# A change to a kernel

A Trainium2 kernel in raw Bass. Each change is traced through the code before it is run; then its result is given, and at the end why.

## The inputs

From the reference program:

~~~python
kernel_name = 'mk_lm_tower_d1_tok_ids1024_r4_bb5fb0'
~~~

The reference program's inputs, by name, type and shape:

~~~text
x: int32 [8, 512]
L0_tok_level_emb: float32 [32, 256]
L0_attn_w_attn: float32 [256, 768]
L0_attn_w_proj: float32 [256, 256]
L0_ffn_w1: float32 [1024, 256]
L0_ffn_conv_w: float32 [1024, 1, 3]
L0_ffn_conv_b: float32 [1024]
L0_ffn_w2: float32 [256, 1024]
~~~

## The kernel

This version passes the check below. Parts that the changes do not touch are left out, as marked.

~~~python
from contextlib import ExitStack
import concourse.bass as bass
from concourse import mybir
ALU = mybir.AluOpType
ACT = mybir.ActivationFunctionType
AX_X = mybir.AxisListType.X
F32 = mybir.dt.float32
BF16 = mybir.dt.bfloat16
F16 = mybir.dt.float16
I32 = mybir.dt.int32
P = 128
B, T = 8, 512
D = 256
H, HD = 16, 16
L = 32
HID = 1024
TT = T // P
DC = D // P
HC = HID // P
QH = P // L
SC = H // QH
SIDE = (1, 2, 3)
EMB_SCALE = 0.15
LN_EPS = 1e-5
QMAX = 127.0
CLIP = 1e-5
ROUND = 12582912.0
LIFT = 256.0
FAR = -(2.0 ** 100)
FINITE = 3.0e38
OPEN = (40.0, 91.0, 123.0)
CLOSE = (41.0, 93.0, 125.0)
KB = len(OPEN + CLOSE) * B
C_ID, C_LEV, C_HEAD8, C_HEAD4, C_SUB1, C_SUB2 = 0, P, P + 1, P + 9, P + 13, P + 14
C_TOKEN, C_SIGN = P + 15, P + 16
C_ALL = P + 24
# ... lines 37 to 47 left out
    rows = np.arange(len(brackets) * B)
# ... lines 49 to 54 left out
def stages(i):
    return {k: not isinstance(i, int) or 0 <= i + k < B for k in range(-1, 4)}
def wait(eng, sem, value):
    if isinstance(value, int) and value <= 0:
        return
    eng.wait_ge(sem, value)
def at(t, b, *rest):
    if isinstance(b, int):
        return t[(slice(None), b) + rest]
    v = t[(slice(None), bass.ds(b, 1)) + rest]
    return v.rearrange("p o a -> p (o a)" if len(v.shape) == 3 else "p o a b -> p (o a) b")
def build(nc, x, level_emb, w_attn, w_proj, w1, conv_w, conv_b, w2, cf, ck, out):
    with ExitStack() as ctx:
        def sb(name, shape, dt):
            return ctx.enter_context(nc.sbuf_tensor(name, shape, dt))
        def sem(name):
            return ctx.enter_context(nc.semaphore(name))
        bank = [ctx.enter_context(nc.psum_tensor(f"bank{n}", [P, 512], F32)) for n in range(8)]
# ... lines 73 to 91 left out
        w2t = sb("w2t", [P, HC, D], F16)
# ... lines 93 to 112 left out
        is_token = sb("is_token", [KB, T], BF16)
# ... lines 114 to 123 left out
        h1 = sb("h1", [P, B, TT, D], F32)
# ... lines 125 to 131 left out
        x_hi = sb("x_hi", [P, TT, D], F16)
        x_lo = sb("x_lo", [P, TT, D], F16)
        xs_t = sb("xs_t", [P, 2 * DC, B, T], F16)
        hid = sb("hid", [P, 2, HC, T], F32)
        expo = [hid[:, r, 0:SC, :] for r in range(2)]
        w1_raw = hid[:, 0, SC:HC, :].rearrange("p c t -> p (c t)")
        w2_raw = hid[:, 1, SC:HC, :].rearrange("p c t -> p (c t)")
        hid_q = [y_norm[:, :, :, :].rearrange("p r t d -> p (r t d)").bitcast(F16).rearrange("p (c t) -> p c t", t=T),
                 sb("hid_q", [P, HC, T], F16)[:, :, :]]
        side = sb("side", [P, len(SIDE), T], F32)
        top = sb("top", [P, T], F32)
        ht = sb("ht", [P, 2, 5, TT], F32)
        hscale = sb("hscale", [P, T], F32)
        names = """rows_gate quantise_gate is_token step_psum w_rounded side_ready side_added low_ready exp_seen lev_side x_in ident_ready emb_in cf_in ck_in wa_in wp_in w1_in w2_in conv_in out_done
            set_up emb_done emb_stat emb_xhat xhat_tp xhat_ready qk_psum q_ready k_ready k_sb v_psum v_ready s_psum s_parts
            s_split tab_ready tab_copied emb_split lev_chain levels_ready wabs wsum_psum wscaled wq_chain wq_ready
            conv_ready
            level_psum onehot_ready count_ready absent_ready score_rows row_max_ready neg_hi_ready neg_lo_ready
            neg_psum neg_ready score_cols exp_ready clamped weighted y_psum rden_ready y_ready yt_psum yt_ready
            h1_psum h1_ready stats_ready st_chain var_ready rstd_ready xn_ready xn_max qs_chain xr_ready xq_ready
            x_hi_ready x_lo_ready xt_psum xt_ready
            p_psum tap_mid tap_left tap_right silu_ready top_ready top_psum top_col hs_chain hs_psum hs_ready
            scaled hid_rounded o_psum out_ready"""
# ... lines 155 to 157 left out
        def _(sp):
            sp.dma_start(ids[:, :], x).then_inc(s["x_in"], 16)
            sp.dma_start(emb[:, :], level_emb).then_inc(s["emb_in"], 16)
            sp.dma_start(cf_sb[:, :], cf).then_inc(s["cf_in"], 16)
            sp.dma_start(r1[3 * L:P, :], ck[0:L, :]).then_inc(s["ck_in"], 16)
            sp.dma_start(r2[0:2 * H, :], ck[L:, :]).then_inc(s["ck_in"], 16)
            sp.dma_start(wa[:, :, :], w_attn).then_inc(s["wa_in"], 16)
            sp.dma_start(w1_raw, w1).then_inc(s["w1_in"], 16)
            sp.dma_start(w2_raw, w2).then_inc(s["w2_in"], 16)
            sp.dma_start(wp[:, :, :], w_proj).then_inc(s["wp_in"], 16)
            sp.dma_start(cw[:, :, :], conv_w).then_inc(s["conv_in"], 16)
            sp.dma_start(cb[:, :], conv_b).then_inc(s["conv_in"], 16)
            with sp.Fori(0, B, 1) as b:
                sp.wait_ge(s["out_ready"], TT * b + TT)
                sp.dma_start(out[bass.ds(b, 1), :, :].rearrange("o (t p) d -> p (o t) d", p=P),
                             h1[:, bass.ds(b, 1), :, :].rearrange("p o t d -> p (o t) d")).then_inc(s["out_done"], 16)
            sp.wait_ge(s["out_done"], 16 * B)
        @block.tensor
        def _(pe):
            pe.wait_ge(s["is_token"], 2)
            nc.tensor.matmul(bank[6][0:B, :], sign_bf[:, :], is_token[:, :], start=True, stop=True).then_inc(s["step_psum"], 1)
            pe.wait_ge(s["cf_in"], 16)
            pe.wait_ge(s["emb_xhat"], 1)
            for j in range(DC):
                mm = nc.tensor.transpose(bank[7][:, j * P:(j + 1) * P], xhat[:, j * P:(j + 1) * P], ident)
            mm.then_inc(s["xhat_tp"], 1)
            pe.wait_ge(s["xhat_ready"], 1)
            pe.wait_ge(s["wa_in"], 16)
            for j in range(DC):
                for c in range(DC):
                    mm = nc.tensor.matmul(bank[0][:, j * P:(j + 1) * P], wa[:, c, j * P:(j + 1) * P],
                                          xhat_t[:, c, :], start=(c == 0), stop=(c == DC - 1))
            mm.then_inc(s["qk_psum"], 1)
            for j in range(DC):
                for c in range(DC):
                    mm = nc.tensor.matmul(bank[1][:, j * L:(j + 1) * L], wa[:, c, D + j * P:D + (j + 1) * P],
                                          xhat_t[:, c, 0:L], start=(c == 0), stop=(c == DC - 1))
            mm.then_inc(s["qk_psum"], 1)
            for c in range(DC):
                mm = nc.tensor.matmul(bank[2][:, 0:D], xhat_t[:, c, :], wa[:, c, 2 * D:3 * D],
                                      start=(c == 0), stop=(c == DC - 1))
            mm.then_inc(s["v_psum"], 1)
            pe.wait_ge(s["q_ready"], 1)
            pe.wait_ge(s["k_ready"], DC)
            for j in range(DC):
                mm = nc.tensor.matmul(bank[3][:, j * 256:(j + 1) * 256], q_t[:, j, :],
                                      k_blk[:, j, :, :].rearrange("p h l -> p (h l)"), start=True, stop=True)
            mm.then_inc(s["s_psum"], 1)
            def spread_levels(b):
                wait(pe, s["row_max_ready"], TT * b)
                pick = ident_bf[:, b:b + 1] if isinstance(b, int) else ident_bf[:, bass.ds(b, 1)]
                nc.tensor.matmul(bank[0][:, :], pick.broadcast_to([P, P]), level_rows[:, :],
                                 start=True, stop=True).then_inc(s["level_psum"], 1)
# ... lines 211 to 225 left out
            def score_cols(b, c):
                if c == 0:
                    pe.wait_ge(s["neg_ready"], b + 1)
                elif c >= 2:
                    pe.wait_ge(s["exp_ready"], SC * b + c - 1)
                o = bank[2 + (c + 1) % 2][:, :]
                nc.tensor.matmul(o, tab_rows[:, c * P:(c + 1) * P], at(onehot, b, slice(None)), start=True, stop=False)
                nc.tensor.matmul(o, head_rows[:, c * P:(c + 1) * P], neg_t[:, :],
                                 start=False, stop=True).then_inc(s["score_cols"], 1)
            def gather_values(b, r, t):
                if t == 0:
                    pe.wait_ge(s["weighted"], 2 * b + 2)
                    wait(pe, s["yt_ready"], 2 * b - 1)
                elif t == 1:
                    wait(pe, s["yt_ready"], 2 * b)
                else:
                    pe.wait_ge(s["y_ready"], TT * b + t - 1)
                w = QH * HD + QH
                for c in range(SC):
                    mm = nc.tensor.matmul(bank[4 + t % 2][:, c * w:(c + 1) * w], expo[r][:, c, t * P:(t + 1) * P],
                                          v_blk[:, c, :], start=True, stop=True)
                mm.then_inc(s["y_psum"], 1)
            def turn_y(b, r, u):
                pe.wait_ge(s["y_ready"], TT * b + 3 + u)
                for t in range(2):
                    for j in range(DC):
                        n = (t * DC + j) * P
                        mm = nc.tensor.transpose(bank[4 + u][:, n:n + P], y_norm[:, r, 2 * u + t, j * P:(j + 1) * P],
                                                 ident)
                mm.then_inc(s["yt_psum"], 1)
            def project(b, u):
                pe.wait_ge(s["yt_ready"], 2 * b + u + 1)
                wait(pe, s["xt_ready"], 2 * (b - 2) + u + 1)
                for t in range(2):
                    n = (2 * u + t) * P
                    o = bank[6 + u][:, t * D:(t + 1) * D]
                    nc.tensor.matmul(o, at(onehot, b, slice(n, n + P)), emb_tab[:, :], start=True, stop=False)
                    for j in range(DC):
                        mm = nc.tensor.matmul(o, y_t[:, u, t, j, :], wp[:, j, :], start=False, stop=(j == DC - 1))
                mm.then_inc(s["h1_psum"], 1)
            def turn_x(b, u):
                if u == 0:
                    pe.wait_ge(s["x_lo_ready"], b + 1)
                last = 2 * (b + 1) + u + 1
                wait(pe, s["h1_ready"], last if not isinstance(b, int) else min(last, 2 * B))
                view = bank[6 + u][:, :].bitcast(F16)
                for t in range(2):
                    for k in range(2 * DC):
                        part = (x_hi, x_lo)[k // DC]
                        n = (t * 2 * DC + k) * P
                        j = k % DC
                        mm = nc.tensor.transpose(view[:, n:n + P], part[:, 2 * u + t, j * P:(j + 1) * P],
                                                 ident_h[:, :])
                mm.then_inc(s["xt_psum"], 1)
            def attend(i, par):
                live = stages(i)
                if live[3]:
                    spread_levels(i + 3)
                for half in range(2):
                    for t in (2 * half, 2 * half + 1):
                        if live[1]:
                            gather_values(i + 1, 1 - par, t)
                    for c in (2 * half, 2 * half + 1):
                        if live[2]:
                            score_cols(i + 2, c)
                if live[3]:
                    score_rows(i + 3, 0)
                    score_rows(i + 3, 1)
                if live[1]:
                    turn_y(i + 1, 1 - par, 0)
                    turn_y(i + 1, 1 - par, 1)
                if live[-1]:
                    turn_x(i - 1, 0)
                    turn_x(i - 1, 1)
                for u in range(2):
                    if live[3]:
                        score_rows(i + 3, 2 + u)
                    if live[1]:
                        project(i + 1, u)
                if live[3]:
                    turn_max(i + 3)
            pe.wait_ge(s["levels_ready"], 1)
            pe.wait_ge(s["ident_ready"], 2)
            pe.wait_ge(s["low_ready"], 2)
            pe.wait_ge(s["s_split"], 5)
            attend(-3, 1)
            pe.wait_ge(s["wabs"], 2)
            pe.wait_ge(s["set_up"], 1)
            nc.tensor.matmul(bank[7][:, 0:2], ones[:, :], wsum[:, :], start=True, stop=True).then_inc(s["wsum_psum"], 1)
            attend(-2, 0)
            pe.wait_ge(s["v_ready"], 2)
            pe.wait_ge(s["wscaled"], 1)
            pe.wait_ge(s["emb_split"], 5)
            pe.wait_ge(s["wp_in"], 16)
            attend(-1, 1)
            attend(0, 0)
            with pe.Fori(1, B - 4, 2) as i:
                for k in range(2):
                    attend(i + k, 1 - k)
            attend(B - 3, 1)
            def expand(b, c):
                if c == 0:
                    pe.wait_ge(s["xt_ready"], 2 * b + 2)
                wait(pe, s["tap_right"], HC * b + c - 3)
                for j in range(DC):
                    for a in range(2):
                        mm = nc.tensor.matmul(bank[c % 4][:, :], w1t[:, j, c * P:(c + 1) * P],
                                              xs_t[:, a * DC + j, bass.ds(b, 1), :].rearrange("p o t -> p (o t)")
                                              if not isinstance(b, int) else xs_t[:, a * DC + j, b, :],
                                              start=(j == 0 and a == 0), stop=(j == DC - 1 and a == 1))
                mm.then_inc(s["p_psum"], 1)
            def turn_top(b):
                pe.wait_ge(s["top_ready"], b + 1)
                wait(pe, s["top_col"], b)
                for t in range(TT):
                    mm = nc.tensor.transpose(bank[4][:, t * P:(t + 1) * P], top[:, t * P:(t + 1) * P], ident)
                mm.then_inc(s["top_psum"], 1)
            def spread_scale(b, r):
                pe.wait_ge(s["hs_chain"], 4 * b + 4)
                wait(pe, s["hs_ready"], b)
                for t in range(TT):
                    mm = nc.tensor.matmul(bank[5][:, t * P:(t + 1) * P],
                                          ht[:, r, 3, t:t + 1].broadcast_to([P, P]), ident, start=True, stop=True)
                mm.then_inc(s["hs_psum"], 1)
            def contract(b, b_par, t):
                if t == 0:
                    pe.wait_ge(s["hid_rounded"], 4 * b + 4)
                    wait(pe, s["out_ready"], TT * b)
                o = bank[6 + t // 2][:, (t % 2) * D:(t % 2 + 1) * D]
                for c in range(HC):
                    mm = nc.tensor.matmul(o, hid_q[b_par][:, c, t * P:(t + 1) * P], w2t[:, c, :],
                                          start=(c == 0), stop=(c == HC - 1))
                mm.then_inc(s["o_psum"], 1)
            def feed(i, par, rows_left=False):
                live = stages(i)
                for c in range(HC):
                    if live[2]:
                        expand(i + 2, c)
                if live[1]:
                    turn_top(i + 1)
                if rows_left:
                    spread_scale(i + 1, 1 - par)
                    turn_x(B - 1, 0)
                    turn_x(B - 1, 1)
                    pe.wait_ge(s["xt_ready"], 2 * B)
                for t in range(TT):
                    if live[0]:
                        contract(i, par, t)
                    if t == 1 and live[1] and not rows_left:
                        spread_scale(i + 1, 1 - par)
            pe.wait_ge(s["wq_ready"], 2)
            pe.wait_ge(s["exp_ready"], SC * B)
            pe.wait_ge(s["row_max_ready"], TT * B)
            for c in range(4):
                expand(0, c)
            for t in range(TT):
                gather_values(B - 1, 1, t)
            expand(0, 4)
            expand(0, 5)
            for u in range(2):
                turn_y(B - 1, 1, u)
            for u in range(2):
                turn_x(B - 3, u)
            expand(0, 6)
            expand(0, 7)
# ... lines 391 to 398 left out
            pe.wait_ge(s["yt_ready"], 2 * B)
            turn_top(0)
            spread_scale(0, 0)
            feed(0, 0, rows_left=True)
            with pe.Fori(1, B - 4, 2) as i:
                for k in range(2):
                    feed(i + k, 1 - k)
            feed(B - 3, 1)
            feed(B - 2, 0)
            feed(B - 1, 1)
        @block.scalar
        def _(act):
            act.wait_ge(s["ck_in"], 32)
            nc.scalar.activation(tab_rows[3 * L:P, :], r1[3 * L:P, :], ACT.Copy).then_inc(s["low_ready"], 1)
            nc.scalar.activation(head_rows[:, :], r2[0:2 * H, :], ACT.Copy).then_inc(s["low_ready"], 1)
            act.wait_ge(s["xhat_tp"], 1)
            nc.scalar.activation(xhat_t[:, :, :].rearrange("p c l -> p (c l)"), bank[7][:, 0:D],
                                 ACT.Copy).then_inc(s["xhat_ready"], 1)
            act.wait_ge(s["qk_psum"], 1)
            nc.scalar.activation(q_t[:, :, :].rearrange("p c l -> p (c l)"), bank[0][:, 0:D],
                                 ACT.Copy, scale=float(HD) ** -0.5).then_inc(s["q_ready"], 1)
            act.wait_ge(s["w1_in"], 16)
            nc.scalar.activation(w1t[:, :, :].rearrange("p c d -> p (c d)"), w1_raw,
                                 ACT.Abs, accum_out=wsum[:, 0:1]).then_inc(s["wabs"], 1)
            act.wait_ge(s["w2_in"], 16)
            nc.scalar.activation(w2t[:, :, :].rearrange("p c d -> p (c d)"), w2_raw,
                                 ACT.Abs, accum_out=wsum[:, 1:2]).then_inc(s["wabs"], 1)
            def put_max(b):
                act.wait_ge(s["neg_psum"], b + 1)
                nc.scalar.activation(neg_t[:, :], bank[2][0:2 * H, 0:T // 2].bitcast(BF16),
                                     ACT.Copy).then_inc(s["neg_ready"], 1)
            def exponent(b, r, c):
                act.wait_ge(s["score_cols"], SC * b + c + 1)
                nc.scalar.activation(expo[r][:, c, :], bank[2 + (c + 1) % 2][:, :], ACT.Exp).then_inc(s["exp_ready"], 1)
            def put_yt(b, u):
                act.wait_ge(s["yt_psum"], 2 * b + u + 1)
                nc.scalar.activation(y_t[:, u, :, :, :].rearrange("p t c k -> p (t c k)"), bank[4 + u][:, :],
                                     ACT.Copy).then_inc(s["yt_ready"], 1)
            def put_h1(b, u):
                act.wait_ge(s["h1_psum"], 2 * b + u + 1)
                nc.scalar.activation(at(h1, b, slice(2 * u, 2 * u + 2), slice(None)),
                                     bank[6 + u][:, :].rearrange("p (t d) -> p t d", d=D), ACT.Copy).then_inc(s["h1_ready"], 1)
            def layer_norm(b, t):
                if t == 0:
                    act.wait_ge(s["rstd_ready"], 2 * b + 2)
                    act.sem_inc(s["rows_gate"], 1)
                nc.scalar.activation(xn[:, t, :], at(h1, b, t, slice(None)), ACT.Identity, bias=st[:, 6, t:t + 1],
                                     scale=st[:, 5, t:t + 1]).then_inc(s["xn_ready"], 1)
            def round_up(b, t):
                act.wait_ge(s["qs_chain"], 4 * b + 4)
                wait(act, s["x_hi_ready"], TT * b)
                nc.scalar.activation(xr[:, t, :], xn[:, t, :], ACT.Identity, bias=round_col[:, :],
                                     scale=st[:, 11, t:t + 1]).then_inc(s["xr_ready"], 1)
            def put_xt(b, u):
                act.wait_ge(s["xt_psum"], 2 * b + u + 1)
                lo, hi = 2 * u * P, (2 * u + 2) * P
                dst = (xs_t[:, :, b, lo:hi] if isinstance(b, int)
                       else xs_t[:, :, bass.ds(b, 1), lo:hi].rearrange("p k o t -> p k (o t)"))
                nc.scalar.activation(dst.rearrange("p k (t m) -> p t k m", m=P),
                                     bank[6 + u][:, :].bitcast(F16).rearrange("p (t k m) -> p t k m", t=2, k=2 * DC),
                                     ACT.Copy).then_inc(s["xt_ready"], 1)
            def attend(i, par):
                live = stages(i)
                if live[2]:
                    exponent(i + 2, par, 0)
                    exponent(i + 2, par, 1)
                for t in range(TT):
                    if live[0]:
                        layer_norm(i, t)
                if live[2]:
                    exponent(i + 2, par, 2)
                    exponent(i + 2, par, 3)
                for u in range(2):
                    if live[1]:
                        put_yt(i + 1, u)
                for u in range(2):
                    if live[-1]:
                        put_xt(i - 1, u)
                for t in range(TT):
                    if live[0]:
                        round_up(i, t)
                for u in range(2):
                    if live[1]:
                        put_h1(i + 1, u)
                if live[3]:
                    put_max(i + 3)
            attend(-3, 1)
            attend(-2, 0)
            act.wait_ge(s["wscaled"], 2)
            for n, v in enumerate((w1_raw, w2_raw)):
                nc.scalar.activation(v, v, ACT.Identity, bias=round_col[:, :],
                                     scale=winv[:, n:n + 1]).then_inc(s["w_rounded"], 1)
            attend(-1, 1)
            attend(0, 0)
            with act.Fori(1, B - 4, 2) as i:
                for k in range(2):
                    attend(i + k, 1 - k)
            attend(B - 3, 1)
            def left_tap(b, r, c):
                act.wait_ge(s["p_psum"], HC * b + c + 1)
                if c == SIDE[0]:
                    wait(act, s["side_added"], len(SIDE) * b)
                nc.scalar.activation(side[:, SIDE.index(c), 1:T], bank[c % 4][:, 0:T - 1], ACT.Copy,
                                     scale=cws[:, c, 0:1]).then_inc(s["side_ready"], 1)
            def middle_tap(b, r, c):
                act.wait_ge(s["p_psum"], HC * b + c + 1)
                if c % 2 == 0:
                    wait(act, s["hid_rounded"], 4 * (b - 2) + c // 2 + 1)
                nc.scalar.activation(hid[:, r, c, :], bank[c % 4][:, :], ACT.Identity, bias=cb[:, c:c + 1],
                                     scale=cws[:, c, 1:2]).then_inc(s["tap_mid"], 1)
            def taps(b, r, q):
                for c in (2 * q, 2 * q + 1):
                    if c in SIDE:
                        left_tap(b, r, c)
                    middle_tap(b, r, c)
            def silu(b, r, q):
                act.wait_ge(s["tap_right"], HC * b + 2 * q + 2)
                if any(c in SIDE for c in (2 * q, 2 * q + 1)):
                    act.wait_ge(s["side_added"], len(SIDE) * b + sum(c <= 2 * q + 1 for c in SIDE))
                v = hid[:, r, 2 * q:2 * q + 2, :].rearrange("p c t -> p (c t)")
                nc.scalar.activation(v, v, ACT.Silu).then_inc(s["silu_ready"], 1)
            def put_scale(b):
                act.wait_ge(s["hs_psum"], b + 1)
                wait(act, s["scaled"], 4 * b)
                nc.scalar.activation(hscale[:, :], bank[5][:, :], ACT.Copy).then_inc(s["hs_ready"], 1)
            def feed(i, par, rows_left=False):
                live = stages(i)
                if live[2]:
                    taps(i + 2, par, 0)
                    taps(i + 2, par, 1)
                    taps(i + 2, par, 2)
                    silu(i + 2, par, 0)
                    silu(i + 2, par, 1)
                    taps(i + 2, par, 3)
                if live[1]:
                    put_scale(i + 1)
                if live[2]:
                    silu(i + 2, par, 2)
                if rows_left:
                    put_xt(B - 1, 0)
                    put_xt(B - 1, 1)
                if live[2]:
                    silu(i + 2, par, 3)
            act.wait_ge(s["y_psum"], TT * (B - 1))
            act.wait_ge(s["wq_ready"], 2)
            act.wait_ge(s["conv_ready"], 1)
            taps(0, 0, 0)
            taps(0, 0, 1)
            for t in range(TT):
                layer_norm(B - 2, t)
            taps(0, 0, 2)
            silu(0, 0, 0)
            for u in range(2):
                put_yt(B - 1, u)
            silu(0, 0, 1)
            for u in range(2):
                put_xt(B - 3, u)
            taps(0, 0, 3)
# ... lines 557 to 584 left out
        def _(pool):
            nc.gpsimd.memset(ones[:, :], 1.0).then_inc(s["set_up"], 1)
            nc.gpsimd.memset(minus_half[:, :], -0.5).then_inc(s["set_up"], 1)
            nc.gpsimd.memset(round_col[:, :], ROUND).then_inc(s["set_up"], 1)
# ... lines 589 to 593 left out
            def weigh(b, r, q):
                pool.wait_ge(s["exp_ready"], SC * b + 2 * q + 2)
                e = expo[r][:, 2 * q:2 * q + 2, :]
                nc.gpsimd.tensor_tensor(e, e, count[:, r:r + 1, :].broadcast_to([P, 2, T]),
                                        ALU.mult).then_inc(s["weighted"], 1)
# ... lines 599 to 603 left out
            def quantise(b):
                pool.wait_ge(s["xr_ready"], TT * b + TT)
                pool.sem_inc(s["quantise_gate"], 1)
                for t in range(TT):
                    nc.gpsimd.tensor_scalar(xq[:, t, :], xr[:, t, :], -ROUND, st[:, 10, t:t + 1],
                                            ALU.add, ALU.mult).then_inc(s["xq_ready"], 1)
                for t in range(TT):
                    nc.gpsimd.tensor_scalar(x_hi[:, t, :], xr[:, t, :], -ROUND, st[:, 10, t:t + 1],
                                            ALU.add, ALU.mult).then_inc(s["x_hi_ready"], 1)
            def low_part(b):
                pool.wait_ge(s["x_hi_ready"], TT * b + TT)
                nc.gpsimd.tensor_tensor(x_lo[:, :, :], xq[:, :, :], x_hi[:, :, :],
                                        ALU.subtract).then_inc(s["x_lo_ready"], 1)
            def attend(i, par):
                live = stages(i)
                if live[-1]:
                    quantise(i - 1)
                if live[0]:
                    root(i)
                if live[2]:
                    weigh(i + 2, par, 0)
                if live[-1]:
                    low_part(i - 1)
                if live[2]:
                    weigh(i + 2, par, 1)
# ... lines 629 to 633 left out
            def add_side(b, r, c):
                n = len(SIDE) * b + SIDE.index(c) + 1
                pool.wait_ge(s["side_ready"], n)
                pool.wait_ge(s["tap_right"], HC * b + c + 1)
                nc.gpsimd.tensor_tensor(hid[:, r, c, 1:T], hid[:, r, c, 1:T], side[:, SIDE.index(c), 1:T],
                                        ALU.add).then_inc(s["side_added"], 1)
            def scale_hidden(b, r, q):
                pool.wait_ge(s["hs_ready"], b + 1)
                v = hid[:, r, 2 * q:2 * q + 2, :]
                nc.gpsimd.tensor_tensor(v, v, hscale[:, :].unsqueeze(1).broadcast_to([P, 2, T]),
                                        ALU.mult).then_inc(s["scaled"], 1)
            def feed(i, par, rows_left=False):
                live = stages(i)
                for c in SIDE[:2]:
                    if live[2]:
                        add_side(i + 2, par, c)
                if live[0]:
                    scale_hidden(i, par, 3)
                for c in SIDE[2:]:
                    if live[2]:
                        add_side(i + 2, par, c)
                if rows_left:
                    quantise(B - 1)
                    low_part(B - 1)
                if live[1]:
                    for q in range(3):
                        scale_hidden(i + 1, 1 - par, q)
            attend(B - 3, 1)
            quantise(B - 3)
            root(B - 2)
            low_part(B - 3)
# ... lines 665 to 670 left out
            for c in SIDE[1:]:
                add_side(1, 1, c)
            for q in range(3):
                scale_hidden(0, 0, q)
            feed(0, 0, rows_left=True)
            with pool.Fori(1, B - 4, 2) as i:
                for k in range(2):
                    feed(i + k, 1 - k)
            feed(B - 3, 1)
            feed(B - 2, 0)
            feed(B - 1, 1)
        @block.vector
        def _(dve):
            V = nc.vector
            dve.wait_ge(s["cf_in"], 16)
            V.tensor_copy(ident_h[:, :], ident).then_inc(s["ident_ready"], 1)
            V.tensor_copy(ident_bf[:, :], ident).then_inc(s["ident_ready"], 1)
            dve.wait_ge(s["emb_in"], 16)
            V.tensor_scalar(emb[:, :], emb[:, :], EMB_SCALE, None, ALU.mult).then_inc(s["emb_done"], 1)
            dve.wait_ge(s["emb_done"], 1)
            V.bn_stats(est[:, :], emb[:, :]).then_inc(s["emb_stat"], 1)
            dve.wait_ge(s["emb_stat"], 1)
            V.bn_aggr(emv[:, 0:2], est[:, :]).then_inc(s["emb_stat"], 1)
            dve.wait_ge(s["emb_stat"], 2)
            V.tensor_scalar(emv[:, 2:3], emv[:, 1:2], LN_EPS, None, ALU.add).then_inc(s["emb_stat"], 1)
            V.tensor_copy(sign_bf[:, :], sign).then_inc(s["is_token"], 1)
            dve.wait_ge(s["x_in"], 16)
            V.tensor_scalar(is_token[:, :], ids[:, :], token, None, ALU.is_equal).then_inc(s["is_token"], 1)
            dve.wait_ge(s["emb_stat"], 4)
            V.tensor_scalar(xhat[:, :], emb[:, :], emv[:, 0:1], emv[:, 3:4], ALU.subtract,
                            ALU.mult).then_inc(s["emb_xhat"], 1)
            V.memset(y_row, 0.0).then_inc(s["lev_chain"], 1)
            dve.wait_ge(s["step_psum"], 1)
            dve.wait_ge(s["lev_chain"], 1)
            V.tensor_tensor_scan(c_sum, bank[6][0:B, :], y_row, 0.0, ALU.add, ALU.add).then_inc(s["lev_chain"], 1)
            dve.wait_ge(s["lev_chain"], 2)
            V.tensor_scalar(y_low, c_sum, -1.0, None, ALU.mult).then_inc(s["lev_chain"], 1)
            V.tensor_scalar(y_high, c_sum, -1.0, float(L - 1), ALU.mult, ALU.add).then_inc(s["lev_chain"], 1)
            dve.wait_ge(s["lev_chain"], 4)
            V.tensor_tensor_scan(y_row, y_low, y_high, 0.0, ALU.max, ALU.min).then_inc(s["lev_chain"], 1)
            dve.wait_ge(s["set_up"], 5)
            dve.wait_ge(s["lev_chain"], 5)
            V.tensor_tensor(level_rows[0:B, :], y_row, c_sum, ALU.add).then_inc(s["levels_ready"], 1)
            def split(src, dst, n, ready, rows):
                V.tensor_copy(t1[:, 0:n], src).then_inc(ready, 1)
                dve.wait_ge(ready, 1)
                V.scalar_tensor_tensor(r1[:, 0:n], t1[:, 0:n], sub1, src, ALU.mult, ALU.add).then_inc(ready, 1)
                dve.wait_ge(ready, 2)
                V.tensor_copy(t2[:, 0:n], r1[:, 0:n]).then_inc(ready, 1)
# ... lines 720 to 748 left out
            def find_max(b, t):
                dve.wait_ge(s["score_rows"], TT * b + t + 1)
                V.tensor_reduce(row_max[:, t, :], bank[(t + 1) % 2][:, :].rearrange("p (h l) -> p h l", l=L),
                                AX_X, ALU.max).then_inc(s["row_max_ready"], 1)
# ... lines 753 to 758 left out
            def normalise(b, r, t):
                w = QH * HD + QH
                view = bank[4 + t % 2][:, 0:SC * w].rearrange("p (c w) -> p c w", w=w)
                dve.wait_ge(s["y_psum"], TT * b + t + 1)
                V.reciprocal(rden[:, t, :].rearrange("p (c j) -> p c j", j=QH),
                             view[:, :, QH * HD:]).then_inc(s["rden_ready"], 1)
                dve.wait_ge(s["rden_ready"], TT * b + t + 1)
                V.tensor_tensor(y_norm[:, r, t, :].rearrange("p (c j d) -> p c j d", j=QH, d=HD),
                                view[:, :, 0:QH * HD].rearrange("p c (j d) -> p c j d", d=HD),
                                rden[:, t, :].rearrange("p (c j) -> p c j", j=QH).unsqueeze(3).broadcast_to([P, SC, QH, HD]),
                                ALU.mult).then_inc(s["y_ready"], 1)
            def h1_tile(b, t):
                return at(h1, b, t, slice(None))
# ... lines 772 to 787 left out
            def find_amax(b):
                dve.wait_ge(s["xn_ready"], TT * b + TT)
                V.tensor_reduce(st[:, 8, :], xn[:, :, :], AX_X, ALU.max, apply_absolute_value=True).then_inc(s["xn_max"], 1)
                dve.wait_ge(s["xn_max"], b + 1)
                V.tensor_scalar(st[:, 9, :], st[:, 8, :], CLIP, None, ALU.max).then_inc(s["qs_chain"], 1)
                dve.wait_ge(s["qs_chain"], 4 * b + 1)
                V.reciprocal(st[:, 8, :], st[:, 9, :]).then_inc(s["qs_chain"], 1)
                V.tensor_scalar(st[:, 10, :], st[:, 9, :], LIFT / QMAX, None, ALU.mult).then_inc(s["qs_chain"], 1)
                dve.wait_ge(s["qs_chain"], 4 * b + 3)
                V.tensor_scalar(st[:, 11, :], st[:, 8, :], QMAX, None, ALU.mult).then_inc(s["qs_chain"], 1)
            def attend(i, par):
                live = stages(i)
                if live[0]:
                    variance(i)
                if live[1]:
                    normalise(i + 1, 1 - par, 0)
                    normalise(i + 1, 1 - par, 1)
                if live[3]:
                    mark_levels(i + 3, 1 - par)
                if live[1]:
                    normalise(i + 1, 1 - par, 2)
                    normalise(i + 1, 1 - par, 3)
                if live[3]:
                    find_max(i + 3, 0)
                    find_max(i + 3, 1)
                if live[0]:
                    find_amax(i)
                if live[3]:
                    find_max(i + 3, 2)
                    find_max(i + 3, 3)
                    negate_max(i + 3)
            attend(-3, 1)
            dve.wait_ge(s["wsum_psum"], 1)
            V.tensor_scalar(wscale[:, :], bank[7][:, 0:2], 1.0 / (D * HID), CLIP, ALU.mult, ALU.max).then_inc(s["wscaled"], 1)
# ... lines 822 to 827 left out
            for n, (v, q) in enumerate(((w1_raw, w1t), (w2_raw, w2t))):
# ... lines 829 to 831 left out
                dve.wait_ge(s["wq_chain"], n + 1)
                V.tensor_scalar(f, f, -1.0, None, ALU.max).then_inc(s["wq_ready"], 1)
            attend(-1, 1)
            attend(0, 0)
# ... lines 836 to 838 left out
            attend(B - 3, 1)
            def outer_taps(b, r, q):
                pair = (2 * q, 2 * q + 1)
                left = [c for c in range(HC) if c not in SIDE]
                for c in pair:
                    if c in left:
                        dve.wait_ge(s["tap_mid"], HC * b + c + 1)
                        V.scalar_tensor_tensor(hid[:, r, c, 1:T], bank[c % 4][:, 0:T - 1], cws[:, c, 0:1],
                                               hid[:, r, c, 1:T], ALU.mult, ALU.add).then_inc(s["tap_left"], 1)
                for c in pair:
                    if c in left:
                        dve.wait_ge(s["tap_left"], len(left) * b + left.index(c) + 1)
                    else:
                        dve.wait_ge(s["tap_mid"], HC * b + c + 1)
                    V.scalar_tensor_tensor(hid[:, r, c, 0:T - 1], bank[c % 4][:, 1:T], cws[:, c, 2:3],
                                           hid[:, r, c, 0:T - 1], ALU.mult, ALU.add).then_inc(s["tap_right"], 1)
            def find_top(b, r):
                dve.wait_ge(s["silu_ready"], 4 * b + 4)
                wait(dve, s["top_psum"], b)
                V.tensor_reduce(top[:, :], hid[:, r, :, :].rearrange("p c t -> p t c"), AX_X, ALU.max,
                                apply_absolute_value=True).then_inc(s["top_ready"], 1)
            def hidden_scale(b, r):
                dve.wait_ge(s["top_psum"], b + 1)
                V.tensor_reduce(ht[:, r, 0, :], bank[4][:, :].rearrange("p (t k) -> p t k", k=P), AX_X,
                                ALU.max).then_inc(s["top_col"], 1)
                dve.wait_ge(s["top_col"], b + 1)
                V.tensor_scalar(ht[:, r, 1, :], ht[:, r, 0, :], CLIP, None, ALU.max).then_inc(s["hs_chain"], 1)
                dve.wait_ge(s["hs_chain"], 4 * b + 1)
                V.reciprocal(ht[:, r, 2, :], ht[:, r, 1, :]).then_inc(s["hs_chain"], 1)
                V.tensor_scalar(ht[:, r, 4, :], ht[:, r, 1, :], wscale[:, 1:2], 1.0 / QMAX, ALU.mult,
                                ALU.mult).then_inc(s["hs_chain"], 1)
                dve.wait_ge(s["hs_chain"], 4 * b + 3)
                V.tensor_scalar(ht[:, r, 3, :], ht[:, r, 2, :], QMAX, None, ALU.mult).then_inc(s["hs_chain"], 1)
            def finish(b, r, t):
                dve.wait_ge(s["o_psum"], TT * b + 2 * (t // 2) + 2)
                V.scalar_tensor_tensor(h1_tile(b, t), bank[6 + t // 2][:, (t % 2) * D:(t % 2 + 1) * D],
                                       ht[:, r, 4, t:t + 1], h1_tile(b, t), ALU.mult, ALU.add).then_inc(s["out_ready"], 1)
            def round_hidden(b, r, q):
                dve.wait_ge(s["scaled"], 4 * b + q + 1)
                if q == 0:
                    wait(dve, s["o_psum"], TT * (b - 1))
                V.tensor_scalar(hid_q[r][:, 2 * q:2 * q + 2, :], hid[:, r, 2 * q:2 * q + 2, :], ROUND, ROUND,
                                ALU.add, ALU.subtract).then_inc(s["hid_rounded"], 1)
            def feed(i, par):
                live = stages(i)
                if live[2]:
                    outer_taps(i + 2, par, 0)
                    outer_taps(i + 2, par, 1)
                if live[0]:
                    round_hidden(i, par, 2)
                if live[1]:
                    find_top(i + 1, 1 - par)
                if live[0]:
                    round_hidden(i, par, 3)
                if live[1]:
                    hidden_scale(i + 1, 1 - par)
                if live[2]:
                    outer_taps(i + 2, par, 2)
                    outer_taps(i + 2, par, 3)
                if live[1]:
                    round_hidden(i + 1, 1 - par, 0)
                if live[0]:
                    for t in range(TT):
                        finish(i, par, t)
                if live[1]:
                    round_hidden(i + 1, 1 - par, 1)
            variance(B - 2)
            outer_taps(0, 0, 0)
            normalise(B - 1, 1, 0)
            normalise(B - 1, 1, 1)
            outer_taps(0, 0, 1)
            normalise(B - 1, 1, 2)
            normalise(B - 1, 1, 3)
            find_amax(B - 2)
            outer_taps(0, 0, 2)
            outer_taps(0, 0, 3)
            outer_taps(1, 1, 0)
            variance(B - 1)
            outer_taps(1, 1, 1)
            find_top(0, 0)
            find_amax(B - 1)
            hidden_scale(0, 0)
            outer_taps(1, 1, 2)
            outer_taps(1, 1, 3)
            round_hidden(0, 0, 0)
            round_hidden(0, 0, 1)
            feed(0, 0)
            with dve.Fori(1, B - 4, 2) as i:
                for k in range(2):
                    feed(i + k, 1 - k)
            feed(B - 3, 1)
            feed(B - 2, 0)
            feed(B - 1, 1)
_INS = ["x", "L0_tok_level_emb", "L0_attn_w_attn", "L0_attn_w_proj", "L0_ffn_w1", "L0_ffn_conv_w", "L0_ffn_conv_b",
        "L0_ffn_w2"]
def kernel(**inputs):
    import numpy as np
    import concourse.bacc as bacc
    from concourse.bass_utils import run_bass_kernel_spmd
    nc = bacc.Bacc("TRN2", target_bir_lowering=False, num_devices=1)
    cf, ck = constants()
    def chunks(a):
        return a.reshape(a.shape[0] // P, P, -1).transpose(1, 0, 2)
# ... lines 942 to 954 left out
    args = [nc.dram_tensor(n, a.shape, mybir.dt.from_np(a.dtype), kind="ExternalInput").ap()
            for n, a in arrays.items()]
    out = nc.dram_tensor("out_0", (B, T, D), F32, kind="ExternalOutput").ap()
# ... lines 958 to 961 left out
~~~

## The check

Each version is built for the chip and then run in the instruction-level simulator with its race detector on. The run must end, and the outputs must be finite and agree with the reference within bounds. A version can fail by a data race, a semaphore race, a deadlock, NaN or inf, wrong values, a read of memory that it has not written, or a refusal by the build. The simulator fills memory that was never written with NaN and refuses most reads of bytes that still belong to an earlier tile.

## Change 1, to the kernel above

~~~diff
--- before.py
+++ after.py
@@ -138,11 +138,12 @@
         w2_raw = hid[:, 1, SC:HC, :].rearrange("p c t -> p (c t)")
         hid_q = [y_norm[:, :, :, :].rearrange("p r t d -> p (r t d)").bitcast(F16).rearrange("p (c t) -> p c t", t=T),
                  sb("hid_q", [P, HC, T], F16)[:, :, :]]
+        o_copy = sb("o_copy", [P, TT, D], F32)
         side = sb("side", [P, len(SIDE), T], F32)
         top = sb("top", [P, T], F32)
         ht = sb("ht", [P, 2, 5, TT], F32)
         hscale = sb("hscale", [P, T], F32)
-        names = """rows_gate quantise_gate is_token step_psum w_rounded side_ready side_added low_ready exp_seen lev_side x_in ident_ready emb_in cf_in ck_in wa_in wp_in w1_in w2_in conv_in out_done
+        names = """rows_gate finish_gate o_copied top_scaled last_out quantise_gate is_token step_psum w_rounded side_ready side_added low_ready exp_seen lev_side x_in ident_ready emb_in cf_in ck_in wa_in wp_in w1_in w2_in conv_in out_done
             set_up emb_done emb_stat emb_xhat xhat_tp xhat_ready qk_psum q_ready k_ready k_sb v_psum v_ready s_psum s_parts
             s_split tab_ready tab_copied emb_split lev_chain levels_ready wabs wsum_psum wscaled wq_chain wq_ready
             conv_ready
@@ -167,11 +168,15 @@
             sp.dma_start(wp[:, :, :], w_proj).then_inc(s["wp_in"], 16)
             sp.dma_start(cw[:, :, :], conv_w).then_inc(s["conv_in"], 16)
             sp.dma_start(cb[:, :], conv_b).then_inc(s["conv_in"], 16)
-            with sp.Fori(0, B, 1) as b:
-                sp.wait_ge(s["out_ready"], TT * b + TT)
+            with sp.Fori(0, B - 1, 1) as b:
+                sp.wait_ge(s["out_ready"], b + 1)
                 sp.dma_start(out[bass.ds(b, 1), :, :].rearrange("o (t p) d -> p (o t) d", p=P),
                              h1[:, bass.ds(b, 1), :, :].rearrange("p o t d -> p (o t) d")).then_inc(s["out_done"], 16)
-            sp.wait_ge(s["out_done"], 16 * B)
+            for t in range(0, TT, 2):
+                sp.wait_ge(s["last_out"], t + 2)
+                sp.dma_start(out[B - 1, t * P:(t + 2) * P, :].rearrange("(t p) d -> p t d", p=P),
+                             h1[:, B - 1, t:t + 2, :]).then_inc(s["out_done"], 16)
+            sp.wait_ge(s["out_done"], 16 * (B + 1))
         @block.tensor
         def _(pe):
             pe.wait_ge(s["is_token"], 2)
@@ -322,7 +327,6 @@
             with pe.Fori(1, B - 4, 2) as i:
                 for k in range(2):
                     attend(i + k, 1 - k)
-            attend(B - 3, 1)
             def expand(b, c):
                 if c == 0:
                     pe.wait_ge(s["xt_ready"], 2 * b + 2)
@@ -350,12 +354,24 @@
             def contract(b, b_par, t):
                 if t == 0:
                     pe.wait_ge(s["hid_rounded"], 4 * b + 4)
-                    wait(pe, s["out_ready"], TT * b)
+                    wait(pe, s["o_copied"], TT * b)
                 o = bank[6 + t // 2][:, (t % 2) * D:(t % 2 + 1) * D]
                 for c in range(HC):
                     mm = nc.tensor.matmul(o, hid_q[b_par][:, c, t * P:(t + 1) * P], w2t[:, c, :],
                                           start=(c == 0), stop=(c == HC - 1))
                 mm.then_inc(s["o_psum"], 1)
+            def contract_last():
+                for q in range(HC // 2):
+                    pe.wait_ge(s["hid_rounded"], 4 * (B - 1) + q + 1)
+                    if q == 0:
+                        pe.wait_ge(s["o_copied"], TT * (B - 1))
+                    for t in range(TT):
+                        for c in (2 * q, 2 * q + 1):
+                            mm = nc.tensor.matmul(bank[(6, 7, 0, 1)[t]][:, 0:D],
+                                                  hid_q[(B - 1) % 2][:, c, t * P:(t + 1) * P], w2t[:, c, :],
+                                                  start=(c == 0), stop=(c == HC - 1))
+                        if q == HC // 2 - 1:
+                            mm.then_inc(s["o_psum"], 1)
             def feed(i, par, rows_left=False):
                 live = stages(i)
                 for c in range(HC):
@@ -373,11 +389,22 @@
                         contract(i, par, t)
                     if t == 1 and live[1] and not rows_left:
                         spread_scale(i + 1, 1 - par)
+            for half in range(2):
+                for t in (2 * half, 2 * half + 1):
+                    gather_values(B - 2, 0, t)
+                for c in (2 * half, 2 * half + 1):
+                    score_cols(B - 1, c)
+            for u in range(2):
+                turn_y(B - 2, 0, u)
+            for u in range(2):
+                turn_x(B - 4, u)
             pe.wait_ge(s["wq_ready"], 2)
             pe.wait_ge(s["exp_ready"], SC * B)
             pe.wait_ge(s["row_max_ready"], TT * B)
             for c in range(4):
                 expand(0, c)
+            for u in range(2):
+                project(B - 2, u)
             for t in range(TT):
                 gather_values(B - 1, 1, t)
             expand(0, 4)
@@ -405,7 +432,7 @@
                     feed(i + k, 1 - k)
             feed(B - 3, 1)
             feed(B - 2, 0)
-            feed(B - 1, 1)
+            contract_last()
         @block.scalar
         def _(act):
             act.wait_ge(s["ck_in"], 32)
@@ -482,18 +509,23 @@
                         put_h1(i + 1, u)
                 if live[3]:
                     put_max(i + 3)
-            attend(-3, 1)
-            attend(-2, 0)
-            act.wait_ge(s["wscaled"], 2)
-            for n, v in enumerate((w1_raw, w2_raw)):
+            def round_weights(n, v):
+                act.wait_ge(s["wscaled"], 2)
                 nc.scalar.activation(v, v, ACT.Identity, bias=round_col[:, :],
                                      scale=winv[:, n:n + 1]).then_inc(s["w_rounded"], 1)
+            attend(-3, 1)
+            exponent(0, 0, 0)
+            exponent(0, 0, 1)
+            round_weights(0, w1_raw)
+            exponent(0, 0, 2)
+            exponent(0, 0, 3)
+            round_weights(1, w2_raw)
+            put_max(1)
             attend(-1, 1)
             attend(0, 0)
             with act.Fori(1, B - 4, 2) as i:
                 for k in range(2):
                     attend(i + k, 1 - k)
-            attend(B - 3, 1)
             def left_tap(b, r, c):
                 act.wait_ge(s["p_psum"], HC * b + c + 1)
                 if c == SIDE[0]:
@@ -506,6 +538,11 @@
                     wait(act, s["hid_rounded"], 4 * (b - 2) + c // 2 + 1)
                 nc.scalar.activation(hid[:, r, c, :], bank[c % 4][:, :], ACT.Identity, bias=cb[:, c:c + 1],
                                      scale=cws[:, c, 1:2]).then_inc(s["tap_mid"], 1)
+            def put_o(b, r, t):
+                act.wait_ge(s["o_psum"], TT * b + 2 * (t // 2) + 2)
+                wait(act, s["out_ready"], b)
+                nc.scalar.activation(o_copy[:, t, :], bank[6 + t // 2][:, (t % 2) * D:(t % 2 + 1) * D], ACT.Copy,
+                                     scale=ht[:, r, 4, t:t + 1]).then_inc(s["o_copied"], 1)
             def taps(b, r, q):
                 for c in (2 * q, 2 * q + 1):
                     if c in SIDE:
@@ -534,16 +571,33 @@
                     put_scale(i + 1)
                 if live[2]:
                     silu(i + 2, par, 2)
+                if live[0]:
+                    for t in range(TT):
+                        put_o(i, par, t)
                 if rows_left:
                     put_xt(B - 1, 0)
                     put_xt(B - 1, 1)
                 if live[2]:
                     silu(i + 2, par, 3)
+            exponent(B - 1, 1, 0)
+            exponent(B - 1, 1, 1)
+            for t in range(TT):
+                layer_norm(B - 3, t)
+            exponent(B - 1, 1, 2)
+            exponent(B - 1, 1, 3)
+            for u in range(2):
+                put_yt(B - 2, u)
+            for u in range(2):
+                put_xt(B - 4, u)
             act.wait_ge(s["y_psum"], TT * (B - 1))
             act.wait_ge(s["wq_ready"], 2)
             act.wait_ge(s["conv_ready"], 1)
             taps(0, 0, 0)
+            for t in range(TT):
+                round_up(B - 3, t)
             taps(0, 0, 1)
+            for u in range(2):
+                put_h1(B - 2, u)
             for t in range(TT):
                 layer_norm(B - 2, t)
             taps(0, 0, 2)
@@ -642,6 +696,11 @@
                 v = hid[:, r, 2 * q:2 * q + 2, :]
                 nc.gpsimd.tensor_tensor(v, v, hscale[:, :].unsqueeze(1).broadcast_to([P, 2, T]),
                                         ALU.mult).then_inc(s["scaled"], 1)
+            def finish(b):
+                pool.wait_ge(s["o_copied"], TT * b + TT)
+                pool.sem_inc(s["finish_gate"], 1)
+                rows = at(h1, b, slice(None), slice(None))
+                nc.gpsimd.tensor_tensor(rows, rows, o_copy[:, :, :], ALU.add).then_inc(s["out_ready"], 1)
             def feed(i, par, rows_left=False):
                 live = stages(i)
                 for c in SIDE[:2]:
@@ -652,6 +711,8 @@
                 for c in SIDE[2:]:
                     if live[2]:
                         add_side(i + 2, par, c)
+                if live[-1]:
+                    finish(i - 1)
                 if rows_left:
                     quantise(B - 1)
                     low_part(B - 1)
@@ -677,8 +738,11 @@
                 for k in range(2):
                     feed(i + k, 1 - k)
             feed(B - 3, 1)
-            feed(B - 2, 0)
-            feed(B - 1, 1)
+            scale_hidden(B - 2, 0, 3)
+            finish(B - 3)
+            scale_hidden(B - 1, 1, 2)
+            scale_hidden(B - 1, 1, 3)
+            finish(B - 2)
         @block.vector
         def _(dve):
             V = nc.vector
@@ -869,10 +933,16 @@
                                 ALU.mult).then_inc(s["hs_chain"], 1)
                 dve.wait_ge(s["hs_chain"], 4 * b + 3)
                 V.tensor_scalar(ht[:, r, 3, :], ht[:, r, 2, :], QMAX, None, ALU.mult).then_inc(s["hs_chain"], 1)
-            def finish(b, r, t):
-                dve.wait_ge(s["o_psum"], TT * b + 2 * (t // 2) + 2)
-                V.scalar_tensor_tensor(h1_tile(b, t), bank[6 + t // 2][:, (t % 2) * D:(t % 2 + 1) * D],
-                                       ht[:, r, 4, t:t + 1], h1_tile(b, t), ALU.mult, ALU.add).then_inc(s["out_ready"], 1)
+            def finish_last(t):
+                r = (B - 1) % 2
+                dve.wait_ge(s["o_psum"], TT * (B - 1) + t + 1)
+                V.scalar_tensor_tensor(h1[:, B - 1, t, :], bank[(6, 7, 0, 1)[t]][:, 0:D], ht[:, r, 4, t:t + 1],
+                                       h1[:, B - 1, t, :], ALU.mult, ALU.add).then_inc(s["last_out"], 1)
+            def scale_last(q):
+                dve.wait_ge(s["hs_ready"], B)
+                v = hid[:, (B - 1) % 2, 2 * q:2 * q + 2, :]
+                V.tensor_tensor(v, v, hscale[:, :].unsqueeze(1).broadcast_to([P, 2, T]),
+                                ALU.mult).then_inc(s["scaled"], 1)
             def round_hidden(b, r, q):
                 dve.wait_ge(s["scaled"], 4 * b + q + 1)
                 if q == 0:
@@ -897,16 +967,13 @@
                     outer_taps(i + 2, par, 3)
                 if live[1]:
                     round_hidden(i + 1, 1 - par, 0)
-                if live[0]:
-                    for t in range(TT):
-                        finish(i, par, t)
                 if live[1]:
                     round_hidden(i + 1, 1 - par, 1)
+            outer_taps(0, 0, 0)
+            outer_taps(0, 0, 1)
             variance(B - 2)
-            outer_taps(0, 0, 0)
             normalise(B - 1, 1, 0)
             normalise(B - 1, 1, 1)
-            outer_taps(0, 0, 1)
             normalise(B - 1, 1, 2)
             normalise(B - 1, 1, 3)
             find_amax(B - 2)
@@ -927,8 +994,16 @@
                 for k in range(2):
                     feed(i + k, 1 - k)
             feed(B - 3, 1)
-            feed(B - 2, 0)
-            feed(B - 1, 1)
+            find_top(B - 1, 1)
+            round_hidden(B - 2, 0, 2)
+            round_hidden(B - 2, 0, 3)
+            hidden_scale(B - 1, 1)
+            scale_last(0)
+            scale_last(1)
+            for q in range(HC // 2):
+                round_hidden(B - 1, 1, q)
+            for t in range(TT):
+                finish_last(t)
 _INS = ["x", "L0_tok_level_emb", "L0_attn_w_attn", "L0_attn_w_proj", "L0_ffn_w1", "L0_ffn_conv_w", "L0_ffn_conv_b",
         "L0_ffn_w2"]
 def kernel(**inputs):
~~~

### Trace

1. The hunks, in order:
- Buffers: adds `o_copy` [P, TT, D] F32 and five semaphores: `finish_gate`, `o_copied`, `top_scaled`, `last_out` and one-per-image use of the old `out_ready`.
- SP: the loop covers images 0..6 on `out_ready` b+1. The last image goes out in two DMAs on `last_out` 2 and 4.
- PE: `attend(5)` is unrolled, and `project(6, u)` moves behind `expand(0, 0..3)`.
- PE: `contract` now waits on `o_copied`. `contract_last` uses banks 6, 7, 0, 1 and replaces `feed(7)`.
- ACT: `round_weights` is woven between exponents 0/1 and 2/3 of image 0. `attend(5)` is unrolled, with `round_up(5)` and `put_h1(6)` among the taps.
- ACT `feed`: `put_o(i, t)` stands after `silu(.., 2)` and before the `rows_left` block.
- Pool: `finish` adds `o_copy` to `h1`. The tail is unrolled, and image 7 keeps only q = 2, 3.
- DVE: `finish` is removed, `finish_last` and `scale_last` are new, `variance(6)` moves behind two `outer_taps`, and the tail is unrolled.

2. Constants: TT = 4, HC = 8, QH = 4, SC = 4, B = 8. `o_copy` adds 4*256*4 = 4096 bytes per partition. The total cannot be formed from the printed lines.

3. Early ACT change: can `round_weights(0)` block? It waits `wscaled` 2 after exponents 0 and 1. PE `score_cols(0, 2)` and `(0, 3)` need `exp_ready` 1 and 2, which those exponents give. The sum matmul waits `wabs` 2 and is issued before PE `attend(-2)`. The DVE lines around `winv` are partly left out. On the printed lines nothing in that chain needs exponent 2. `w1_raw` is `hid[:, 0, 4:8]` and `expo[0]` is `hid[:, 0, 0:4]`, so they are disjoint. No fault is visible.

4. Unrolled `attend(5)`: can `project(6)` behind `expand(0, 3)` lock?
- `project(6, u)` needs `yt_ready` 13, 14 and `xt_ready` 9, 10. ACT issues `put_yt(6)` and `put_xt(4)` before `taps(0, 0, 0)`.
- ACT `taps(0, 0, 0)` and `(0, 0, 1)` need `p_psum` 1..4, issued before `project(6)`. `put_h1(6)` follows them.
- DVE `variance(6)` comes after `outer_taps(0, 0, 1)`, which needs `tap_mid` 4 or less. Then `normalise(7, ..)` feeds `gather_values(7, 1, 2)`.
- `round_up(5)` needs `qs_chain` 24, from `find_amax(5)`, whose `xn_ready` 24 comes from `layer_norm(5)` above.
- Taps write `hid[:, 0]`, which `gather_values(6, 0, ..)` read. `act.wait_ge(s["y_psum"], TT * (B - 1))` = 28 covers it.
No cycle in this part.

5. Steady state of the new output path. `put_o(b)` waits `o_psum` 4b+2 or 4b+4 and `out_ready` b, so `o_copy` is free once `finish(b-1)` has run. `finish(b)` waits `o_copied` 4b+4. `contract(b+1)` waits `o_copied` 4(b+1), so banks 6 and 7 have been read. Middle trip i = 3: Pool `finish(2)` needs `o_copied` 12, from ACT's previous feed; then `put_o(3)` needs `out_ready` 3, which closes. `ht[:, r, 4, :]` is overwritten by `hidden_scale(b+2)`, after `find_top(b+2)` on `silu_ready` 4(b+2)+4. That last silu is issued after `put_o(b)` on ACT, which the Trainium skill describes as a strict FIFO queue. `at(h1, b, slice(None), slice(None))` gives [P, TT, D], matching `o_copy`. Operands are SBUF on Pool, and ACT does the PSUM read, so the engines are legal.

6. First trip, i = 0, with `rows_left`. PE `feed(0, 0, rows_left=True)` issues:
- `expand(2, 0..7)`, `turn_top(1)`, `spread_scale(1, 1)`, `turn_x(7, 0)`, `turn_x(7, 1)`;
- then `pe.wait_ge(s["xt_ready"], 2 * B)`, that is 16;
- only then `contract(0, 0, t)`, the first increments of `o_psum`.
ACT `feed` with the flag issues taps and silus, `put_scale(1)`, `silu(2, 0, 2)`, then `put_o(0, 0)`, whose first line is `act.wait_ge(s["o_psum"], TT * b + 2 * (t // 2) + 2)` = 2. Only behind it stand `put_xt(B - 1, 0)` and `put_xt(B - 1, 1)`, which raise `xt_ready` to 15 and 16.

7. Is the ACT call with the flag really at i = 0? Its call line is left out, but the printed passing code fixes it. `turn_x(7)` on PE stands behind `expand(2, 7)`, which waits `tap_right` 8*2+4 = 20, and so needs ACT's taps of image 2. With the flag at i = -1, `put_xt(7)` would precede those taps and the passing kernel would stop. With the flag at i = 1, ACT's `taps(3, ..)` would need `expand(3, ..)`, which PE issues behind the `xt_ready` 16 wait, and it would stop as well. So i = 0, where `stages(0)[0]` is true and `put_o(0, ..)` is issued.

8. Can anything else satisfy either wait? `o_psum` is raised only by `contract` and `contract_last`, both later on PE. `xt_ready` is raised only by `put_xt`. After images 0..6 it stands at 14, and image 7's two are behind `put_o` on ACT. PE waits for ACT, ACT waits for PE, and both run in program order. The cycle holds on every schedule. Before the change no `o_psum` wait stood on ACT ahead of `put_xt(7)`; DVE's `finish` did that work.

9. Tail, `scaled`. After image 6 the count is 28. DVE `scale_last(0)`, `(1)` and Pool `scale_hidden(7, 1, 2)`, `(7, 1, 3)` all raise `scaled`, with no order between the engines. `round_hidden(7, 1, 0)` waits 29, which Pool's increment for q = 2 can meet instead of DVE's q = 0. At 31, either two DVE plus one Pool or one DVE plus two Pool increments suffice. `top_scaled` is named but used by no printed line. This is a second fault, a semaphore race, but it lies at image 7.

10. `contract_last`: each t has its own bank, so `start=(c == 0)` of one group cannot clear another's bits. Banks 0 and 1 were last read by taps of image 7, ordered before `hid_rounded` 29 through the silu and `find_top` chain. Banks 6 and 7 are covered by `o_copied` 28. `finish_last(t)` waits 28+t+1, matching the order of increments. SP's total 7*16 + 2*16 = 144 = 16*(B+1) agrees.

11. Weighing: the ambiguous `scaled` counts of step 9 are real, but execution must get past image 0's contraction to reach them. The cycle of steps 6 to 8 comes in the first `feed` and does not depend on timing. The forecast is that the run stops with PE on `xt_ready` 16 and ACT on `o_psum` 2, and that DVE, Pool and SP then starve behind them.

Verdict before the run: it deadlocks (chance of passing: 3 in 100).

### Result

The version deadlocked.

~~~text
DeadlockException: Deadlock detected!
simulate(): machine quiescent with 13 timeline(s) still parked — deadlock:
  Core 0: ACT waits for PE, PE waits for ACT.
  The program has branches, so an instruction said to be still to come may never run.
  Core 0: ACT is stuck at I-2009 (Activation, kernel.py:544): o_psum (Sem198) is 0 and must be >= 2. PE I-1014 (Matmult, kernel.py:360) would add 1, but comes 8 instructions after I-1006, where PE is stuck; 23 more instructions would add to it.
  Core 0: PE is stuck at I-1006 (EventSemaphore, just before kernel.py:360): xt_ready (Sem184) is 14 and must be >= 16. ACT I-2017 (Activation, kernel.py:484) would a
~~~

## Trying a fix

Steps 6 to 8 found it: ACT's I-2009 is `put_o(0, 0)`, with `o_psum` 0 of 2; PE's I-1006 awaits `xt_ready`, 14 of 16. The message is cut at PE's missing increment. `put_xt(7, ..)` must precede `put_o`. Step 9's mixed `scaled` counts also need separate semaphores.

~~~diff
--- before.py
+++ after.py
@@ -572,10 +572,10 @@
                 if live[2]:
                     silu(i + 2, par, 2)
+                if rows_left:
+                    put_xt(B - 1, 0)
+                    put_xt(B - 1, 1)
                 if live[0]:
                     for t in range(TT):
                         put_o(i, par, t)
-                if rows_left:
-                    put_xt(B - 1, 0)
-                    put_xt(B - 1, 1)
                 if live[2]:
                     silu(i + 2, par, 3)
@@ -943,7 +943,11 @@
                 v = hid[:, (B - 1) % 2, 2 * q:2 * q + 2, :]
                 V.tensor_tensor(v, v, hscale[:, :].unsqueeze(1).broadcast_to([P, 2, T]),
-                                ALU.mult).then_inc(s["scaled"], 1)
+                                ALU.mult).then_inc(s["top_scaled"], 1)
             def round_hidden(b, r, q):
-                dve.wait_ge(s["scaled"], 4 * b + q + 1)
+                last = isinstance(b, int) and b == B - 1
+                if last and q < 2:
+                    dve.wait_ge(s["top_scaled"], q + 1)
+                else:
+                    dve.wait_ge(s["scaled"], 4 * b + q + 1 - (2 if last else 0))
                 if q == 0:
                     wait(dve, s["o_psum"], TT * (b - 1))
~~~

`put_xt(7, ..)` needs only the transposes that PE issues before its wait, so `xt_ready` reaches 16 and `contract(0, ..)` can feed `put_o`. `silu(2, 0, 3)` still follows `put_o`, which keeps the reuse of `ht` ordered. Image 7 now takes `top_scaled` 1 and 2 from DVE and `scaled` 29 and 30 from Pool. The residual risk is the left-out ACT tail: a call `feed(B - 1, 1)` there would issue `put_o(7, ..)` on banks that `contract_last` lays out differently. Chance of passing: 84 in 100.

The patched version passed the check.

The run confirms that the patched version passes, with the `put_xt` move and the separate `top_scaled` counts tested together, so neither hunk is proven alone; it was not run on a chip. The patch cures the cycle and, by the code, the semaphore race. The first hunk changes only the place of `put_o(0, ..)`: it now stands behind both `put_xt` calls. The forecast's `feed(B - 1, 1)` on ACT was a guess at left-out lines. Separate semaphores are one cure for step 9, not the only one: ordering the uncounted increments after the wait, or after the increments that it counts, would also do.

## Why change 1 failed

The deciding rule for the deadlock is in the code: in one engine's program, a wait must not stand ahead of an increment that its own satisfaction depends on, whether directly or through another engine. Before the change `finish` on DVE waited for `o_psum`, so ACT reached `put_xt` freely. A chip would hang too (not run). The Trainium skill's PSUM page calls the ScalarE queue strict FIFO, and its TensorE page keeps matmuls in program order, so neither engine can pass its wait.

For step 9 the rule is that a count says how many increments arrived, not which engine made them; an increment that a wait does not count is safe if ordered after the wait or after the increments that it counts. Before the change Pool alone raised `scaled`.

The trace in hindsight. The cause is the real one, decided by steps 6 and 8. Step 1 is false in "adds `o_copy` [P, TT, D] F32 and five semaphores": the diff adds four names, `finish_gate`, `o_copied`, `top_scaled` and `last_out`; `out_ready` already existed.

Step 7 rested on a left-out ACT call line and inferred i = 0 from the PE order; the message bears it out. Step 3 rested partly on left-out DVE lines.

Step 9's second fault stands in the code, but the failing run stopped before reaching it: 29 on `scaled` can be met by Pool's q = 2. The patched version does not have it: DVE increments `top_scaled`, and the waits on `scaled` for q = 2 and 3 become 29 and 30, met by Pool alone.

To carry over. When work that waits on another engine moves to a new queue, list what stands behind that wait in every trip, special ones included (here the one with `rows_left`), and check that the producing engine does not need any of it before it produces. When a second engine takes over part of a counted job, give its increments their own semaphore, or order those that a wait does not count after that wait or after the increments that it counts.
